# A change to a kernel

A Trainium2 kernel in raw Bass. Each change is traced through the code before it is run; then its result is given, and at the end why.

## The inputs

The reference program's inputs, by name, type and shape:

~~~text
x: float32 [32, 256, 128]
adj: int32 [256, 256]
L0_gnn_W: float32 [128, 128]
L0_gnn_a: float32 [256, 1]
L0_ffn_ln_w: float32 [128]
L0_ffn_ln_b: float32 [128]
L0_ffn_W: float32 [128, 128]
L0_ffn_b: float32 [128]
L1_gnn_W: float32 [128, 128]
L1_gnn_a: float32 [256, 1]
L1_ffn_Wr: float32 [128, 8]
L1_ffn_W1s: float32 [128, 512]
L1_ffn_b1s: float32 [512]
L1_ffn_W2s: float32 [512, 128]
L1_ffn_b2s: float32 [128]
L1_ffn_W1p: float32 [8, 128, 512]
L1_ffn_b1p: float32 [8, 512]
L1_ffn_W2p: float32 [8, 512, 128]
L1_ffn_b2p: float32 [8, 128]
~~~

## The kernel

This version passes the check below. Parts that the changes do not touch are left out, as marked.

~~~python
from contextlib import ExitStack
import concourse.bass as bass
from concourse import mybir
ACT = mybir.ActivationFunctionType
ALU = mybir.AluOpType
AX = mybir.AxisListType
F32 = mybir.dt.float32
BF16 = mybir.dt.bfloat16
I32 = mybir.dt.int32
P = 128
C = 128
B, N = 32, 256
HB = N // P
T = B * HB
EPS = 1e-5
BIG = 2.0 ** 100
ALPHA = 0.2
ITERS = 30
GT4 = 4
G = T // GT4
SETS = G // 4
HS = 100.0
E, F = 8, 512
FC = F // P
ES = E + 1
PARTS = 2
TP = T // PARTS
R = 256
RS = R // P
AHEAD = 14
CR = C + 2
NCH = 2 * TP * P // R + E - 1
GP = G // PARTS
class Item:
    def __init__(self, i, slot):
        self.i, self.slot = i, slot
    def first(self, n):
        return isinstance(self.i, int) and self.i < n
def build_program(nc, x, adj, gW0, ga0, lnw, lnb, fW, fb, gW1, ga1, Wr, W1s, b1s, W2s, b2s, W1p, b1p, W2p, b2p, out):
    with ExitStack() as ctx:
        def sb(name, shape, dt=F32):
            return ctx.enter_context(nc.sbuf_tensor(name, shape, dt))
        def sem(name):
            return ctx.enter_context(nc.semaphore(name))
        ps = ctx.enter_context(nc.psum_tensor("ps", [P, 8, 512], F32))
        X = sb("X", [P, T * C])
# ... lines 47 to 67 left out
        WT = sb("WT", [P, C])
# ... lines 69 to 79 left out
        def scratch(*shape):
            n = 1
            for d in shape:
                n *= d
            a = spare[:, taken[0]:taken[0] + n]
            taken[0] += n
            names = "abcd"[:len(shape)]
            return a.rearrange(f"p ({' '.join(names)}) -> p {' '.join(names)}", **dict(zip(names[1:], shape[1:])))
# ... lines 88 to 91 left out
        xn = scratch(2, HB, C)
# ... lines 93 to 97 left out
        S = sb("S", [P, 2, HB])
# ... lines 99 to 112 left out
        fmv = sb("fmv", [P, T, 2])
        fve = sb("fve", [P, T])
        frs = sb("frs", [P, T])
        frh = sb("frh", [P, T])
        TH = sb("TH", [P, 2, 4, 512])
        wide = sb("wide", [P, T * CR])
        GG = wide[:, 0:T * C].rearrange("p (a b n) -> p a b n", a=4, n=512)
# ... lines 120 to 137 left out
        def graph_sems(n):
            names = ("stats1 stats var rstd nr xn xnT_ps xnT wh_ps wh score w02 leaky probs prT_ps prT pv rinv hn he t2 t3 done").split()
            return {k: sem(f"g{n}_{k}") for k in names}
# ... lines 141 to 143 left out
        es = {k: sem(f"e_{k}") for k in
              ("st1 stats ve rs xn xT_ps xT lg math lgsub exp onehot prefix w pos consts iota zero "
               "up hid y bias added comb").split()}
# ... lines 147 to 154 left out
        def Xb(b):
            return X[:, bass.ds(b * (HB * C), HB * C)].rearrange("p (t c) -> p t c", t=HB)
        ctx.enter_context(nc.allow_non_contiguous_dma(reason="small columns of weights, once"))
        block = ctx.enter_context(nc.Block())
        WLOADS = 22
        XCH = 8
        def loads(sp):
# ... lines 162 to 167 left out
            for k in range(XCH):
                sp.dma_start(X[:, k * n * C:(k + 1) * n * C].rearrange("p (t c) -> p t c", c=C),
                             xs[:, k * n:(k + 1) * n, :]).then_inc(s_x, 16)
                if k == 0:
                    sp.dma_start(fWd[:], fW).then_inc(s_w2, 16)
                    sp.dma_start(lnw_b[:], lnw.rearrange("(a c) -> a c", a=1).broadcast_to([P, C])).then_inc(s_w2, 16)
                    sp.dma_start(lnb_b[:], lnb.rearrange("(a c) -> a c", a=1).broadcast_to([P, C])).then_inc(s_w2, 16)
                    sp.dma_start(fb_c[:], fb.rearrange("(c a) -> c a", a=1)).then_inc(s_w2, 16)
            sp.dma_start(Wr_s[:], Wr).then_inc(s_w3, 16)
# ... lines 177 to 180 left out
            sp.dma_start(b1[:, E], b1s.rearrange("(k p) -> p k", p=P)).then_inc(s_w3, 16)
            sp.dma_start(b2[:, 0:E, :], b2p.rearrange("(a e) c -> a e c", a=1).broadcast_to([P, E, C])).then_inc(s_w3, 16)
            sp.dma_start(b2[:, E, :], b2s.rearrange("(a c) -> a c", a=1).broadcast_to([P, C])).then_inc(s_w3, 16)
        def graph_vector(v, n, start, tail):
            g = gs[n]
            start(v)
            def body(s):
                a, c, b = s.back(-1), s.back(1), s.back(2)
                if a:
                    for t in range(HB):
                        if t == 0 and not a.first(2):
                            v.wait_ge(g["xn"], a.i - 1)
                        nc.vector.bn_stats(st[:, a.slot, t, :], Xb(a.i)[:, t, :]).then_inc(g["stats1"], 1)
                if b:
# ... lines 195 to 214 left out
                if c:
# ... lines 216 to 218 left out
                    for t in range(HB):
                        nc.vector.tensor_tensor_reduce(q[:, k, t, :], sj, cap[:, n, t, :], 1.0, -3.0e38, ALU.add,
                                                       ALU.max, S[:, k, t:t + 1]).then_inc(g["score"], 1)
                if a:
                    if not b:
# ... lines 224 to 239 left out
                if f:
                    v.wait_ge(g["t2"], f.i + 1)
                    if not f.first(2):
                        v.wait_ge(g["done"], f.i - 1)
                    nc.vector.scalar_tensor_tensor(out=t3[:, f.slot], in0=hn[:, f.slot], scalar=0.0, in1=t2[:, f.slot],
                                                   op0=ALU.max, op1=ALU.add).then_inc(g["t3"], 1)
                if d:
                    nc.vector.reciprocal(rinv[:, d.slot, :], rsum[:, d.w4, :]).then_inc(g["rinv"], 1)
                if c:
                    v.wait_ge(g["score"], 5 * c.i + 4)
                    nc.vector.scalar_tensor_tensor(out=nm[:, k, :], in0=z2[:, k, :], scalar=-1.0, in1=n1[:, k, :],
                                                   op0=ALU.mult, op1=ALU.min).then_inc(g["score"], 1)
                if d:
                    v.wait_ge(g["rinv"], d.i + 1)
# ... lines 254 to 260 left out
        def graph_pool(p, n):
            g = gs[n]
            def body(s):
                a, f = s.back(-1), s.back(6)
                if a:
                    p.wait_ge(g["var"], a.i + 1)
                    if not a.first(2):
                        p.wait_ge(g["xn"], a.i - 1)
                    nc.gpsimd.tensor_tensor(rstd[:, a.slot, :], ve[:, a.slot, :], half[:, 0:HB],
                                            ALU.pow).then_inc(g["rstd"], 1)
                def bc(z):
                    return z[:, a.slot, :].unsqueeze(2).broadcast_to([P, HB, C])
                if a:
                    p.wait_ge(g["rstd"], a.i + 1)
                    if not a.first(2):
                        p.wait_ge(g["xnT_ps"], a.i - 1)
                    nc.gpsimd.tensor_tensor(xn[:, a.slot], Xb(a.i), bc(rstd), ALU.mult).then_inc(g["nr"], 1)
                    nc.gpsimd.tensor_tensor(nr[:, a.slot, :], nmean[:, a.slot, :], rstd[:, a.slot, :],
                                            ALU.mult).then_inc(g["nr"], 1)
                if f:
                    p.wait_ge(g["t3"], f.i + 1)
                    nc.gpsimd.tensor_tensor(Xb(f.i), Xb(f.i), t3[:, f.slot], ALU.add).then_inc(g["done"], 1)
                if a:
                    p.wait_ge(g["nr"], 2 * a.i + 2)
                    nc.gpsimd.tensor_tensor(xn[:, a.slot], xn[:, a.slot], bc(nr), ALU.add).then_inc(g["xn"], 1)
            graph_pipeline(p, body)
        def graph_tensor(t_, n):
            g = gs[n]
            def body(s):
# ... lines 290 to 300 left out
                if a:
                    t_.wait_ge(g["xn"], a.i + 1)
                    if not a.first(1):
                        t_.wait_ge(g["xnT"], a.i)
# ... lines 305 to 330 left out
        def graph_scalar(a_, n):
            g = gs[n]
            def body(s):
# ... lines 334 to 374 left out
                if e:
                    a_.wait_ge(g["hn"], e.i + 1)
                    if not e.first(2):
                        a_.wait_ge(g["t2"], e.i - 1)
                    nc.scalar.activation(he[:, e.slot], hn[:, e.slot], ACT.Exp).then_inc(g["he"], 1)
            graph_pipeline(a_, body)
        def graph_pipeline(eng, body, tail=None):
            pipeline4(eng, body, B, tail)
# ... lines 383 to 386 left out
                def __init__(self, v, r):
                    self.v, self.r = v, r
                def back(self, lag):
                    if isinstance(self.v, int):
                        i = self.v - lag
                        if not 0 <= i < total:
                            return None
                        it = Item(i, i % 2)
                        it.w4 = i % 4
                        return it
                    it = Item(self.v - lag, (self.r - lag) % 2)
                    it.w4 = (self.r - lag) % 4
                    return it
# ... lines 400 to 408 left out
        NS = ITERS * SETS
        def chain_stats(v, r):
            v.wait_ge(gs[0]["done"], (r + 1) * B // SETS)
            for t in range(16 * r, 16 * r + 16):
                if t % 16 == 0 and r >= 2:
# ... lines 414 to 422 left out
        def chain_vector(v):
            def first(L, j):
                gidx = 4 * L + j
                if j == 0:
                    v.wait_ge(fs["rs"], L + 1)
                    nc.vector.tensor_scalar(frh[:, 16 * L:16 * L + 16], frs[:, 16 * L:16 * L + 16], HS, None,
                                            ALU.mult).then_inc(fs["rh"], 1)
# ... lines 430 to 437 left out
            def slot(L, r, hps=True, lag1=True, lag2=True, firsts=False):
                def hp(j):
                    v.wait_ge(fs["tanh"], L * 4 + (j + 1))
                    nc.vector.tensor_tensor(TH[:, r % 2, j, :], ps[:, j, :], TH[:, r % 2, j, :],
                                            ALU.add).then_inc(fs["hp"], 1)
                    if firsts:
                        first(L + 1, j)
                def bn(M, k, q, j):
                    v.wait_ge(fs["silu"], M * 4 + (j + 1))
                    for i in range(4):
                        nc.vector.bn_stats(cst[:, k, 4 * j + i, :], GG[:, q, j, i * C:(i + 1) * C]).then_inc(fs["bn"], 1)
                k = (r - 1) % 2
                M = L - 1
# ... lines 451 to 457 left out
                if lag1:
                    v.wait_ge(fs["bn"], M * 16 + 16)
                    nc.vector.tensor_tensor(vd[:, k, :], f6[:, :, 1], f6[:, :, 4], ALU.subtract).then_inc(fs["var"], 1)
                    nc.vector.tensor_tensor(vs2[:, k, :], f6[:, :, 2], f6[:, :, 5], ALU.add).then_inc(fs["var"], 1)
                if lag2:
# ... lines 463 to 502 left out
            def tanh(L, r, j):
                if isinstance(L, int) and L < SETS:
                    a_.wait_ge(fs["z0"], L * 4 + j + 1)
                else:
                    a_.wait_ge(fs["z"], L * 4 + (j + 1 - 4 * SETS))
                if not (isinstance(L, int) and L < 2):
                    a_.wait_ge(fs["silu"], (L - 2) * 4 + (j + 1))
                nc.scalar.activation(TH[:, r % 2, j, :], ps[:, j, :], ACT.Tanh, scale=1.0 / HS).then_inc(fs["tanh"], 1)
            def silu(L, r, j):
                a_.wait_ge(fs["hp"], L * 4 + (j + 1))
                if not (isinstance(L, int) and L < 4):
                    a_.wait_ge(fs["tr"], (L - 4) * 4 + (j + 1))
                nc.scalar.activation(GG[:, r, j, :], TH[:, r % 2, j, :], ACT.Silu, scale=1.0 / HS).then_inc(fs["silu"], 1)
            def copy(M, r, j):
                a_.wait_ge(fs["tr"], M * 4 + (j + 1))
                nc.scalar.copy(GTr[:, 4 * r + j, :], ps[:, 4 + j, :]).then_inc(fs["gt"], 1)
            def slot(L, r, lag2=True, ahead=True):
                for j in range(4):
                    silu(L, r, j)
                    if j < 2:
                        tanh(L, r, j + 2)
                    elif ahead:
                        tanh(L + 1, (r + 1) % SETS, j - 2)
                    if lag2:
                        copy(L - 2, (r - 2) % SETS, j)
# ... lines 528 to 539 left out
        def chain_pool(p):
            for r in range(SETS):
                p.wait_ge(fs["ve"], r + 1)
                nc.gpsimd.tensor_tensor(frs[:, 16 * r:16 * r + 16], fve[:, 16 * r:16 * r + 16], half[:, 0:16],
                                        ALU.pow).then_inc(fs["rs"], 1)
            def slot(M, r):
                k = r % 2
                p.wait_ge(fs["var"], M * 5 + 5)
                if not (isinstance(M, int) and M < 2):
                    p.wait_ge(fs["scaled_v"], M - 1)
                    p.wait_ge(fs["scaled_p"], M * 3 - 3)
                nc.gpsimd.tensor_tensor(vr[:, k, :], vvar[:, k, :], half[:, 0:16], ALU.pow).then_inc(fs["pow"], 1)
                p.wait_ge(fs["pow"], M + 1)
                for j in range(3):
                    gg = GG[:, r, j, :].rearrange("p (t c) -> p t c", t=4)
                    nc.gpsimd.tensor_tensor(gg, gg, vr[:, k, 4 * j:4 * j + 4].unsqueeze(2).broadcast_to([P, 4, C]),
                                            ALU.mult).then_inc(fs["scaled_p"], 1)
# ... lines 557 to 561 left out
        def chain_tensor(t_):
            def z(L, r, j):
                t_.wait_ge(fs["gt"], (L - SETS) * 4 + (j + 1))
                if isinstance(L, int) and L > NS:
                    t_.wait_ge(fs["out"], (L - NS - 1) * 4 + j + 1)
                else:
                    t_.wait_ge(fs["hp"], (L - 1) * 4 + (j + 1))
                nc.tensor.matmul(ps[:, j, :], ones3[:], vrow[:], start=True, stop=False, skip_group_check=True)
                for i in range(4):
                    last = nc.tensor.matmul(ps[:, j, i * C:(i + 1) * C], GTr[:, 4 * r + j, i * P:(i + 1) * P], WT[:],
                                            start=False, stop=(i == 3), skip_group_check=True)
                last.then_inc(fs["z"], 1)
            def tr(M, r, j):
                if j < 3:
                    t_.wait_ge(fs["scaled_p"], M * 3 + (j + 1))
                else:
                    t_.wait_ge(fs["scaled_v"], M + 1)
                if not (isinstance(M, int) and M < 1):
                    t_.wait_ge(fs["gt"], (M - 1) * 4 + (j + 1))
                for i in range(4):
                    last = nc.tensor.transpose(ps[:, 4 + j, i * P:(i + 1) * P], GG[:, r, j, i * C:(i + 1) * C], ident[:])
                last.then_inc(fs["tr"], 1)
            def slot(L, r, lag2, now, ahead):
                for j in range(4):
                    if j < 1:
                        if now:
                            z(L, r, j + 3)
                    elif ahead:
                        z(L + 1, (r + 1) % SETS, j - 1)
                    if lag2:
                        tr(L - 2, (r - 2) % SETS, j)
# ... lines 593 to 599 left out
        def prep_vector(v):
# ... lines 601 to 605 left out
            def link(ins):
                c[0] += 1
                ins.then_inc(s_prep, 1)
                v.wait_ge(s_prep, c[0])
# ... lines 610 to 612 left out
            for t in range(HB):
                e = edge[:, t, t * P:(t + 1) * P]
                link(nc.vector.tensor_tensor(e, e, ident[:], ALU.max))
            link(nc.vector.tensor_scalar(cap[:, 0], edge[:], -1.0, BIG, ALU.add, ALU.mult))
            for n in range(2):
# ... lines 618 to 627 left out
            link(nc.vector.tensor_tensor(fWl[:], fWd[:], lnb_b[:], ALU.mult))
            link(nc.vector.reduce_sum(fsum[:, 0:1], fWw[:], AX.X))
            link(nc.vector.reduce_sum(fsum[:, 1:2], fWl[:], AX.X))
            link(nc.vector.tensor_scalar(fmean[:], fsum[:, 0:1], 1.0 / C, None, ALU.mult))
            link(nc.vector.tensor_scalar(fWc[:], fWw[:], fmean[:], HS, ALU.subtract, ALU.mult))
            link(nc.vector.tensor_scalar(v3[:, 3:4], fsum[:, 1:2], fb_c[:], HS, ALU.add, ALU.mult))
            link(nc.vector.tensor_copy(v3h[:, 0:1], v3[:, 3:4]))
            link(nc.vector.tensor_copy(v3[:, 0:1], v3h[:, 0:1]))
            link(nc.vector.tensor_tensor(v3[:, 1:2], v3[:, 3:4], v3[:, 0:1], ALU.subtract))
            link(nc.vector.tensor_copy(v3h[:, 1:2], v3[:, 1:2]))
            link(nc.vector.tensor_copy(v3[:, 2:3], v3h[:, 1:2]))
            link(nc.vector.tensor_tensor(v3[:, 2:3], v3[:, 1:2], v3[:, 2:3], ALU.subtract))
            link(nc.vector.tensor_copy(v3[:, 1:2], v3h[:, 1:2]))
            nc.vector.tensor_copy(v3h[:, 3:4], v3[:, 3:4]).then_inc(s_prep, 1)
# ... lines 642 to 646 left out
        PREP = 5 + 10 + 14 + 1
        def prep_tensor(t_):
            t_.wait_ge(s_id, 1)
            t_.wait_ge(s_w1, 16 * 5)
            for n in range(2):
                if n:
                    t_.wait_ge(s_prep, 5 + 5 * n - 4 + 0)
                nc.tensor.transpose(ps[:, 0, 0:C], gW[n][:], ident[:]).then_inc(s_prepT, 1)
                t_.wait_ge(s_prep, 5 + 5 * n + 1)
                if n:
                    t_.wait_ge(s_prep, 5 + 5 * n)
                nc.tensor.matmul(ps[:, 1, 0:2], gWT[n][:], gA[n][:], start=True, stop=True).then_inc(s_prepT, 1)
            t_.wait_ge(s_prep, PREP)
            nc.tensor.transpose(ps[:, 0, 0:C], fWc[:], ident[:])
            nc.tensor.matmul(ps[0:3, 1, 0:C], v3[:, 0:3], ident[:], start=True, stop=True).then_inc(s_prepT, 1)
        rows_in = [nc.dram_tensor(f"rows_in{h}", (NCH * R, CR), F32, kind="Internal").ap() for h in range(PARTS)]
        rows_out = [nc.dram_tensor(f"rows_out{h}", (2 * TP * P + 2 * R, C), F32, kind="Internal").ap()
                    for h in range(PARTS)]
        xrow = wide[:].rearrange("p (t c) -> p t c", c=CR)
        xnall = xrow[:, :, 0:C]
        xall = GTr
        YB = spare[:].rearrange("p (g k t c) -> p g k t c", g=GP, k=2, c=C)
        YA = wide[:, 0:T * C].rearrange("p (g k t c) -> p g k t c", g=GP, k=2, c=C)
        small = sb("small", [P, 7 * T * E])
        def view(i, n=1):
            a = small[:, i * T * E:(i + n) * T * E]
            return a.rearrange("p (k t e) -> p k t e", k=n, e=E) if n > 1 else a.rearrange("p (t e) -> p t e", e=E)
        lg, ex, c1, cnt, inc = (view(i) for i in range(5))
        oh = view(5, 2)
        both = sb("both", [P, T * E], BF16)
        mx = sb("mx", [P, T])
        down8 = sb("down8", [P, E])
        base8 = sb("base8", [P, PARTS, E])
# ... lines 680 to 713 left out
            def __init__(self, i, half, quarter, r):
                self.i, self.half, self.quarter = i, half, quarter
                self.s2, self.s4 = r % 2, r % 4
            def first(self, n):
                return isinstance(self.i, int) and self.i < n
        def unrolled(eng, body, first, count, ahead, lag):
            def at(i):
                return Of(i, i // 2, i // 4, i) if first <= i < first + count else None
            lo = first + lag + 2
            trips = (first + count - ahead - lo) // 4
# ... lines 724 to 726 left out
                for u in range(4):
                    def of(n, u=u):
                        c = lo + u - n
                        return Of(k * 4 + c, k * 2 + c // 2, k + c // 4, c)
                    body(of)
            for s in range(lo + 4 * trips, first + count + lag):
                body(lambda n, s=s: at(s - n))
        def route_stats(v, gi):
            v.wait_ge(gs[1]["done"], 2 * gi + 2)
            for t in range(4 * gi, 4 * gi + 4):
                nc.vector.bn_stats(fst[:, t, :], X[:, t * C:(t + 1) * C]).then_inc(es["st1"], 1)
            for t in range(4 * gi, 4 * gi + 4):
                v.wait_ge(es["st1"], t + 1)
                last = nc.vector.bn_aggr(fmv[:, t, :], fst[:, t, :])
            last.then_inc(es["stats"], 1)
            v.wait_ge(es["stats"], gi + 1)
            nc.vector.tensor_scalar(fve[:, 4 * gi:4 * gi + 4], fmv[:, 4 * gi:4 * gi + 4, 1], EPS, None,
                                    ALU.add).then_inc(es["ve"], 1)
        links = [0]
        PREFIX_BANK = (6, 7)
        def link(v, ins):
            links[0] += 1
            ins.then_inc(es["math"], 1)
            v.wait_ge(es["math"], links[0])
        def route_vector(v):
            for gi in range(G):
                if gi + 4 < G:
                    route_stats(v, gi + 4)
                v.wait_ge(es["rs"], gi + 1)
                for t in range(4 * gi, 4 * gi + 4):
                    last = nc.vector.tensor_scalar(xnall[:, t, :], X[:, t * C:(t + 1) * C], fmv[:, t, 0:1],
                                                   frs[:, t:t + 1], ALU.subtract, ALU.mult)
                last.then_inc(es["xn"], 1)
            v.wait_ge(es["iota"], 2 + 2 * E + 1)
            link(v, nc.vector.tensor_copy(xrow[:, :, C], tok_i[:]))
            v.wait_ge(es["lg"], G)
            lps = ps[:, 2, :].rearrange("p (t e) -> p t e", e=E)
            link(v, nc.vector.tensor_reduce(mx[:], lps, AX.X, ALU.max))
            nc.vector.tensor_tensor(lg[:], lps, mx[:].unsqueeze(2).broadcast_to([P, T, E]), ALU.subtract).then_inc(es["lgsub"], 1)
            v.wait_ge(es["exp"], 1)
            link(v, nc.vector.tensor_reduce(mx[:], ex[:], AX.X, ALU.add))
            link(v, nc.vector.reciprocal(mx[:], mx[:]))
            link(v, nc.vector.tensor_tensor(ex[:], ex[:], mx[:].unsqueeze(2).broadcast_to([P, T, E]), ALU.mult))
            link(v, nc.vector.tensor_copy(lg[:], ex[:]))
        def route_part(v, h):
            col = slice(h * TP, (h + 1) * TP)
            bank = ps[:, PREFIX_BANK[h], :].rearrange("p (k t e) -> p k t e", k=2, e=E)
            l, o, c, n, i, x = lg[:, col], oh[:, :, col], c1[:, col], cnt[:, col], inc[:, col], ex[:, col]
            m = mx[:, col]
            def bc(a):
                return a.unsqueeze(2).broadcast_to([P, TP, E])
            def row(a):
                return a.unsqueeze(1).broadcast_to([P, TP, E])
            for k in range(2):
                link(v, nc.vector.tensor_reduce(m, l, AX.X, ALU.max))
                link(v, nc.vector.tensor_tensor(c, l, bc(m), ALU.is_equal))
                link(v, nc.vector.tensor_tensor(c, c, row(down8[:]), ALU.mult))
                link(v, nc.vector.tensor_reduce(m, c, AX.X, ALU.max))
                link(v, nc.vector.tensor_tensor(o[:, k], c, bc(m), ALU.is_equal))
                if k == 0:
                    link(v, nc.vector.scalar_tensor_tensor(out=l, in0=o[:, 0], scalar=-2.0, in1=l,
                                                           op0=ALU.mult, op1=ALU.add))
            nc.vector.tensor_tensor(both[:, h * TP * E:(h + 1) * TP * E].rearrange("p (t e) -> p t e", e=E),
                                    o[:, 0], o[:, 1], ALU.add).then_inc(es["onehot"], 1)
            yield
            v.wait_ge(es["prefix"], h + 1)
            link(v, nc.vector.tensor_copy(n, bank[:, 1]))
            for e in range(E):
                last = nc.vector.tensor_tensor_scan(i[:, :, e], ones[:, 0:TP], n[:, :, e], 0.0, ALU.mult, ALU.add)
            link(v, last)
            link(v, nc.vector.tensor_tensor(n, i, n, ALU.subtract))
            link(v, nc.vector.tensor_tensor(n, bank[:, 0], n, ALU.add))
            tot = i[:, TP - 1, :]
            link(v, nc.vector.tensor_scalar(tot_i[:, h], tot, float(R - 1), None, ALU.add))
            link(v, nc.vector.tensor_scalar(tot_i[:, h], tot_i[:, h], R.bit_length() - 1, None,
                                            ALU.logical_shift_right))
            link(v, nc.vector.tensor_copy(chk[:, h], tot_i[:, h]))
            link(v, nc.vector.tensor_tensor_scan(cend[:, h], ones[:, 0:E], chk[:, h], 0.0, ALU.mult, ALU.add))
            link(v, nc.vector.tensor_tensor(base8[:, h], cend[:, h], chk[:, h], ALU.subtract))
            link(v, nc.vector.tensor_scalar(base8[:, h], base8[:, h], float(R), None, ALU.mult))
            link(v, nc.vector.tensor_tensor(n, n, row(base8[:, h]), ALU.add))
            for k in range(2):
                link(v, nc.vector.tensor_tensor(c, o[:, k], n, ALU.mult))
                link(v, nc.vector.tensor_reduce(posf[:, k, col], c, AX.X, ALU.add))
            link(v, nc.vector.tensor_tensor(c, o[:, 1], row(eidx[:]), ALU.mult))
            link(v, nc.vector.tensor_reduce(xrow[:, col, C + 1], c, AX.X, ALU.add))
            nc.vector.tensor_copy(pos[:, :, col], posf[:, :, col]).then_inc(es["pos"], 1)
            yield
            link(v, nc.vector.tensor_tensor(c, o[:, 0], o[:, 1], ALU.add))
            link(v, nc.vector.tensor_tensor(c, c, x, ALU.mult))
            link(v, nc.vector.tensor_reduce(m, c, AX.X, ALU.add))
            link(v, nc.vector.reciprocal(m, m))
            link(v, nc.vector.tensor_tensor(l, c, bc(m), ALU.mult))
            for k in range(2):
                link(v, nc.vector.tensor_tensor(c, o[:, k], l, ALU.mult))
                link(v, nc.vector.tensor_reduce(wk[:, k, col], c, AX.X, ALU.add))
            jb = jdx[:].unsqueeze(2).broadcast_to([P, NCH, E])
            link(v, nc.vector.tensor_tensor(msk[:], jb, cend[:, h].unsqueeze(1).broadcast_to([P, NCH, E]), ALU.is_ge))
            link(v, nc.vector.tensor_reduce(ej[:, h], msk[:], AX.X, ALU.add))
            nc.vector.tensor_scalar(table[:, h, :], ej[:, h], float(E - 1), None, ALU.min).then_inc(es["w"], 1)
            v.wait_ge(es["w"], h + 1)
            yield
        def route_pool_consts(p):
            nc.gpsimd.memset(empty[:, :, :, 0:C], 0.0).then_inc(s_zeros, 1)
            nc.gpsimd.memset(empty[:, :, :, C + 1:CR], -1.0).then_inc(s_zeros, 1)
            nc.gpsimd.iota(own_i[:], pattern=[[1, 2 * RS]], base=2 * TP * P,
                           channel_multiplier=2 * RS).then_inc(s_zeros, 1)
            nc.gpsimd.iota(tok_i[:], pattern=[[0, PARTS], [P, TP]], base=0, channel_multiplier=1
                           ).then_inc(es["iota"], 1)
            p.wait_ge(s_zeros, 3)
            nc.gpsimd.tensor_copy(empty[:, :, :, C], own_i[:].rearrange("p (a b) -> p a b", a=2)).then_inc(s_zeros, 1)
            nc.gpsimd.iota(jdx_i[:], pattern=[[1, NCH]], base=0, channel_multiplier=0).then_inc(es["iota"], 1)
            for e in range(E):
                nc.gpsimd.memset(down8[:, e:e + 1], float(E - e)).then_inc(es["iota"], 1)
                nc.gpsimd.memset(eidx[:, e:e + 1], float(e)).then_inc(es["iota"], 1)
            p.wait_ge(es["iota"], 2 + 2 * E)
            nc.gpsimd.tensor_copy(jdx[:], jdx_i[:]).then_inc(es["iota"], 1)
            nc.gpsimd.memset(ones_h[:], 1.0).then_inc(es["consts"], 1)
            nc.gpsimd.memset(upper[:], 0.0).then_inc(es["consts"], 1)
            p.wait_ge(es["consts"], 2)
            nc.gpsimd.affine_select(out=upper[:], in_=upper[:], compare_op=ALU.is_ge, fill=1.0, base=0,
                                    pattern=[[-1, P]], channel_multiplier=1).then_inc(es["consts"], 1)
        def route_pool(p):
            for gi in range(G):
                p.wait_ge(es["ve"], gi + 1)
                nc.gpsimd.tensor_tensor(frs[:, 4 * gi:4 * gi + 4], fve[:, 4 * gi:4 * gi + 4], half[:, 0:4],
                                        ALU.pow).then_inc(es["rs"], 1)
            p.wait_ge(es["pos"], 1)
            p.wait_ge(s_pad, 16 * 2 * PARTS)
            p.wait_ge(es["xn"], G)
            for t in range(TP):
                scatter(0, t, 0)
                scatter(0, t, 1)
        def scatter(h, t, k):
            ind = pos[:, k, t:t + 1]
            nc.gpsimd.indirect_dma_start(rows_in[h], bass.IndirectOffsetOnAxis(ap=ind, axis=0),
                                         wide[:, t * CR:(t + 1) * CR], None).then_inc(s_scatter[h], 16)
        def route_tensor(t_):
            t_.wait_ge(gs[1]["done"], B)
            t_.wait_ge(s_w3, 16 * 14)
            def logits(gi):
                t_.wait_ge(es["xT"], gi + 1)
                for t in range(4 * gi, 4 * gi + 4):
                    last = nc.tensor.matmul(ps[:, 2, t * E:(t + 1) * E], xall[:, gi, (t % 4) * P:(t % 4 + 1) * P],
                                            Wr_s[:], start=True, stop=True)
                last.then_inc(es["lg"], 1)
            for gi in range(G):
                t_.wait_ge(es["xn"], gi + 1)
                if gi >= 2:
                    t_.wait_ge(es["xT"], gi - 1)
                for i in range(4):
                    last = nc.tensor.transpose(ps[:, gi % 2, i * P:(i + 1) * P], xnall[:, 4 * gi + i, :], ident[:])
                last.then_inc(es["xT_ps"], 1)
                if gi >= 1:
                    logits(gi - 1)
            logits(G - 1)
            t_.wait_ge(es["consts"], 3)
            prefix(t_, 0)
        def prefix(t_, h):
            t_.wait_ge(es["onehot"], h + 1)
            n = TP * E
            nc.tensor.matmul(ps[:, PREFIX_BANK[h], 0:n], upper[:], both[:, h * n:(h + 1) * n], start=True, stop=True)
            nc.tensor.matmul(ps[:, PREFIX_BANK[h], n:2 * n], ones_h[:], both[:, h * n:(h + 1) * n], start=True,
                             stop=True).then_inc(es["prefix"], 1)
        def route_scalar(a_):
            for gi in range(G):
                a_.wait_ge(es["xT_ps"], gi + 1)
                nc.scalar.copy(xall[:, gi, :], ps[:, gi % 2, :]).then_inc(es["xT"], 1)
            a_.wait_ge(es["lgsub"], 1)
            nc.scalar.activation(ex[:], lg[:], ACT.Exp).then_inc(es["exp"], 1)
        def straight(body, first, after):
            for s in range(-1, GP):
                def of(n, s=s):
                    i = first + s - n
                    return Of(i, i // 2, i // 4, i) if first <= i < first + GP else None
                body(of)
                after(s)
        def shared(part):
            first = part * GP
            def tensor(t_):
                def body(of):
                    b, c = of(-1), of(0)
                    for f in range(FC):
                        if b:
                            if not b.first(1):
                                t_.wait_ge(es["hid"], b.i * FC + (f - FC + 1))
                            nc.tensor.matmul(ps[:, f, :], W1s_s[:, f * P:(f + 1) * P],
                                             xall[:].rearrange("p g n -> p (g n)")[:, bass.ds(b.i * 512, 512)],
                                             start=True, stop=True).then_inc(es["up"], 1)
                        if c:
                            y = ps[:, 4 + c.s2, :]
                            if f == 0:
                                if not c.first(2):
                                    t_.wait_ge(es["added"], c.i - 1)
                            t_.wait_ge(es["hid"], c.i * FC + (f + 1))
                            for i in range(4):
                                last = nc.tensor.matmul(y[:, i * C:(i + 1) * C], hh[:, c.s2, f, i * P:(i + 1) * P],
                                                        W2s_s[:, f, :], start=(f == 0 and i == 0), stop=(f == FC - 1),
                                                        skip_group_check=True)
                            if f == FC - 1:
                                last.then_inc(es["y"], 1)
                if part == 0:
                    straight(body, first, lambda s: prefix(t_, 1) if s == 1 else None)
                else:
                    unrolled(t_, body, first, GP, 1, 0)
            def scalar(a_):
                def body(of):
                    b = of(-1)
                    if b:
                        for f in range(FC):
                            a_.wait_ge(es["up"], b.i * FC + (f + 1))
                            if f == 0 and not b.first(2):
                                a_.wait_ge(es["y"], b.i - 1)
                            nc.scalar.activation(hh[:, b.s2, f, :], ps[:, f, :], ACT.Gelu,
                                                 bias=b1[:, E, f:f + 1]).then_inc(es["hid"], 1)
                unrolled(a_, body, first, GP, 1, 0)
            def vector(v):
                def body(of):
                    c = of(0)
                    if c:
                        xb = X[:, bass.ds(c.i * 512, 512)]
                        xt = xb.rearrange("p (t c) -> p t c", c=C)
                        nc.vector.tensor_tensor(xt, xt, b2[:, E:ES, :].broadcast_to([P, GT4, C]), ALU.add
                                                ).then_inc(es["bias"], 1)
                        v.wait_ge(es["bias"], c.i + 1)
                        v.wait_ge(es["y"], c.i + 1)
                        nc.vector.tensor_tensor(xb, ps[:, 4 + c.s2, :], xb, ALU.add).then_inc(es["added"], 1)
                if part == 0:
                    route = route_part(v, 1)
                    straight(body, first, lambda s: next(route) if s in (0, 2, 4) else None)
                else:
                    done = [0]
                    def back(s):
                        if s < 1:
                            return
                        upto = (s - 1) * GP // (GP // 2 - 1) if s < GP // 2 else GP + (s + 1 - GP // 2) * 2
                        for gi in range(done[0], G if s == GP - 1 else min(upto, first + s + 1)):
                            v.wait_ge(es["added"], gi + 1)
                            combine(v, gi)
                            done[0] = gi + 1
                    straight(body, first, back)
            return tensor, scalar, vector
        def chunks(part):
            first = part * NCH
            def tensor(t_):
                def body(of):
                    a, b, c = of(-2), of(-1), of(0)
                    if a:
                        t_.wait_ge(c_load[a.s4], (a.quarter + 1) * 16)
                        if not a.first(2):
                            t_.wait_ge(cs["xT"], a.i - 1)
                        for i in range(RS):
                            last = nc.tensor.transpose(ps[:, 6 + a.s2, i * P:(i + 1) * P], xg[:, a.s4, i, 0:C], ident[:])
                        last.then_inc(cs["xT_ps"], 1)
                    for f in range(FC):
                        if b:
                            if f == 0:
                                t_.wait_ge(cs["xT"], b.i + 1)
                                t_.wait_ge(cs["weights"], b.i + 1)
                            if not b.first(1):
                                t_.wait_ge(cs["hid"], b.i * FC + (f - FC + 1))
                            nc.tensor.matmul(ps[:, f, 0:R], W1b[b.s4][:, f * P:(f + 1) * P], xgT[:, b.s2, :],
                                             start=True, stop=True).then_inc(cs["up"], 1)
                        if c:
# ... lines 991 to 994 left out
                            for i in range(RS):
                                last = nc.tensor.matmul(y[:, i * C:(i + 1) * C], hc[:, c.s2, f, i * P:(i + 1) * P],
                                                        W2b[:, c.s4, f, :], start=(f == 0 and i == 0),
                                                        stop=(f == FC - 1), skip_group_check=True)
# ... lines 999 to 1017 left out
            def vector(v):
                def body(of):
                    a, c = of(-3), of(0)
                    if c:
# ... lines 1022 to 1024 left out
                        nc.vector.tensor_scalar(same[:, c.s4, :], xg[:, c.s4, :, C + 1],
                                                ej[:, part, bass.ds(c.i - first, 1)], float(TP * P), ALU.is_equal,
                                                ALU.mult).then_inc(cs["same"], 1)
                        nc.vector.tensor_tensor(yb[:, c.s2, :].rearrange("p (s c) -> p s c", s=RS),
                                                ps[:, 4 + c.s2, 0:RS * C].rearrange("p (s c) -> p s c", s=RS),
                                                b2b[:, c.s4:c.s4 + 1, :].broadcast_to([P, RS, C]),
                                                ALU.add).then_inc(cs["ycopy"], 1)
                        v.wait_ge(cs["same"], c.i + 1)
# ... lines 1033 to 1039 left out
                        nc.vector.tensor_copy(W2b[:, a.s4].rearrange("p k c -> p (k c)"), w[:, bass.ds(e * F, F)])
                        w = b2[:].rearrange("p e c -> p (e c)")
                        nc.vector.tensor_copy(b2b[:, a.s4, :], w[:, bass.ds(e * C, C)])
                        w = b1[:].rearrange("p e k -> p (e k)")
                        nc.vector.tensor_copy(b1b[:, a.s4, :], w[:, bass.ds(e * FC, FC)]).then_inc(cs["weights"], 1)
                if part == 0:
                    v.wait_ge(s_experts, 16 * 2 * E)
                unrolled(v, body, first, NCH, 3, 0)
            def sync(sp):
                sp.wait_ge(es["w"], PARTS)
                sp.wait_ge(s_scatter[part], 16 * 2 * TP)
                rin = rows_in[part].rearrange("(j s p) c -> j p s c", p=P, s=RS)
                def body(of):
                    a = of(-3)
                    if a:
                        if not a.first(4):
                            sp.wait_ge(cs["ydst"], a.i - 3)
                        sp.dma_start(xg[:, a.s4], rin[bass.ds(a.i - first, 1)].rearrange("a p s c -> (a p) s c")
                                     ).then_inc(c_load[a.s4], 16)
                unrolled(sp, body, first, NCH, 3, 0)
            def pool(p):
                moves = [(TP + i, k) for i in range(TP) for k in range(2)] if part == 0 else []
                if part == 0:
                    p.wait_ge(es["pos"], 2)
                for i in range(NCH):
                    for _ in range(min(len(moves), AHEAD if i == 0 else -(-len(moves) // max(1, NCH - 4 - i)))):
                        scatter(1, *moves.pop(0))
                    p.wait_ge(cs["ydst"], first + i + 1)
                    u = (first + i) % 4
                    for q in range(RS):
                        nc.gpsimd.indirect_dma_start(rows_out[part],
                                                     bass.IndirectOffsetOnAxis(ap=ydst[:, u, q:q + 1], axis=0),
                                                     yb[:, u % 2, q * C:(q + 1) * C], None
                                                     ).then_inc(c_store[u % 2], 16)
            return tensor, scalar, vector, sync, pool
        def clear_rows(sp):
            sp.wait_ge(s_zeros, 4)
            for h in range(PARTS):
                n = NCH // 2
                two = empty[:].rearrange("p a s c -> p (a s c)")
                sp.dma_start(rows_in[h][0:n * 2 * R, :].rearrange("(j p s) c -> p j (s c)", p=P, s=2 * RS),
                             two.unsqueeze(1).broadcast_to([P, n, 2 * RS * CR])).then_inc(s_pad, 16)
                sp.dma_start(rows_in[h][n * 2 * R:, :].rearrange("(p s) c -> p (s c)", s=2 * RS),
                             two[0:P // 2, :]).then_inc(s_pad, 16)
        def expert_weights(sp):
            sp.wait_ge(gs[1]["done"], B)
            for e in range(E):
                sp.dma_start(W1all[:, e, :], W1p[e]).then_inc(s_experts, 16)
                sp.dma_start(W2all[:, e], W2p[e].rearrange("(k p) d -> p k d", p=P)).then_inc(s_experts, 16)
        def results(sp, part):
            n = (part + 1) * NCH
            for u in range(2):
                sp.wait_ge(c_store[u], 16 * RS * ((n + 1 - u) // 2))
            dst = YB if part else YA
            src = rows_out[part][0:2 * TP * P, :].rearrange("(k g t p) c -> g p k t c", k=2, g=GP, p=P)
            for g in range(GP):
                for k in range(2):
                    sp.dma_start(dst[:, g, k], src[g, :, k]).then_inc(s_back[part * GP + g], 16)
        def combine(v, gi):
            g, src = gi % GP, YB if gi >= GP else YA
            v.wait_ge(s_back[gi], 16 * 2)
            for k in range(2):
                for i in range(GT4):
                    t = gi * GT4 + i
                    xt = X[:, t * C:(t + 1) * C]
                    last = nc.vector.scalar_tensor_tensor(out=xt, in0=src[:, g, k, i, :], scalar=wk[:, k, t:t + 1],
                                                          in1=xt, op0=ALU.mult, op1=ALU.add)
                last.then_inc(es["comb"], 1)
                if k == 0:
                    v.wait_ge(es["comb"], 2 * gi + 1)
        def stores(sp):
            o = out.rearrange("b (t p) c -> p (b t) c", p=P)
            for g in range(G):
                sp.wait_ge(es["comb"], 2 * g + 2)
                sp.dma_start(o[:, g * GT4:(g + 1) * GT4, :],
                             X[:, g * 512:(g + 1) * 512].rearrange("p (t c) -> p t c", c=C)).then_inc(s_out, 16)
            sp.wait_ge(s_out, 16 * G)
        shA, shB = shared(0), shared(1)
        chA, chB = chunks(0), chunks(1)
        def moe_vector(v):
            route_vector(v)
            for _ in route_part(v, 0):
                pass
            shA[2](v)
            chA[2](v)
            chB[2](v)
            shB[2](v)
        def moe_tensor(t_):
            route_tensor(t_)
            shA[0](t_)
            t_.wait_ge(es["added"], GP)
            t_.wait_ge(es["w"], PARTS)
            chA[0](t_)
            chB[0](t_)
            t_.wait_ge(cs["ycopy"], 2 * NCH)
            shB[0](t_)
        def moe_scalar(a_):
            route_scalar(a_)
            shA[1](a_)
            chA[1](a_)
            chB[1](a_)
            shB[1](a_)
        def moe_pool(p):
            route_pool(p)
            chA[4](p)
            chB[4](p)
        def moe_sync(sp):
            expert_weights(sp)
            chA[3](sp)
            chB[3](sp)
            results(sp, 0)
            results(sp, 1)
            stores(sp)
        @block.sync
        def _(sp):
            loads(sp)
            clear_rows(sp)
            moe_sync(sp)
        @block.vector
        def _(v):
            prep_vector(v)
            v.wait_ge(s_prepT, 5)
            graph_vector(v, 0, lambda v: v.wait_ge(s_x, 16 * XCH),
                         lambda k: chain_stats(v, k - 2) if k in (2, 3) else None)
            chain_vector(v)
            v.wait_ge(fs["out"], G)
            graph_vector(v, 1, lambda v: None,
                         lambda k: route_stats(v, k - 2) if 2 <= k <= 5 else None)
            moe_vector(v)
        @block.gpsimd
        def _(p):
            nc.gpsimd.memset(ident[:], 0.0).then_inc(s_id0, 1)
            p.wait_ge(s_id0, 1)
            nc.gpsimd.affine_select(out=ident[:], in_=ident[:], compare_op=ALU.not_equal, fill=1.0, base=0,
                                    pattern=[[-1, P]], channel_multiplier=1).then_inc(s_id, 1)
            route_pool_consts(p)
            p.wait_ge(s_c, 2)
            graph_pool(p, 0)
            chain_pool(p)
            graph_pool(p, 1)
            moe_pool(p)
        @block.tensor
        def _(t_):
            prep_tensor(t_)
            t_.wait_ge(s_ready, 1)
            graph_tensor(t_, 0)
            t_.wait_ge(gs[0]["hn"], B)
            chain_tensor(t_)
            t_.wait_ge(fs["out"], G)
            graph_tensor(t_, 1)
            t_.wait_ge(gs[1]["hn"], B)
            moe_tensor(t_)
        @block.scalar
        def _(a_):
            graph_scalar(a_, 0)
            chain_scalar(a_)
            graph_scalar(a_, 1)
            moe_scalar(a_)
_INS = ['x', 'adj', 'L0_gnn_W', 'L0_gnn_a', 'L0_ffn_ln_w', 'L0_ffn_ln_b', 'L0_ffn_W', 'L0_ffn_b', 'L1_gnn_W',
        'L1_gnn_a', 'L1_ffn_Wr', 'L1_ffn_W1s', 'L1_ffn_b1s', 'L1_ffn_W2s', 'L1_ffn_b2s', 'L1_ffn_W1p',
        'L1_ffn_b1p', 'L1_ffn_W2p', 'L1_ffn_b2p']
def kernel(**inputs):
# ... lines 1202 to 1207 left out
    for name in _INS:
        a = _np.ascontiguousarray(inputs[name])
        arrays[f"in_{name}"] = a
        args.append(nc.dram_tensor(f"in_{name}", a.shape, _mybir.dt.from_np(a.dtype), kind="ExternalInput").ap())
    out = nc.dram_tensor("out", (B, N, C), _mybir.dt.float32, kind="ExternalOutput").ap()
# ... lines 1213 to 1216 left out
~~~

## The check

Each version is built for the chip and then run in the instruction-level simulator with its race detector on. The run must end, and the outputs must be finite and agree with the reference within bounds. A version can fail by a data race, a semaphore race, a deadlock, NaN or inf, wrong values, a read of memory that it has not written, or a refusal by the build. The simulator fills memory that was never written with NaN and refuses most reads of bytes that still belong to an earlier tile.

## Change 1, to the kernel above

~~~diff
--- before.py
+++ after.py
@@ -748,26 +748,39 @@
             links[0] += 1
             ins.then_inc(es["math"], 1)
             v.wait_ge(es["math"], links[0])
+        def normalise(v, gi):
+            v.wait_ge(es["rs"], gi + 1)
+            for t in range(4 * gi, 4 * gi + 4):
+                last = nc.vector.tensor_scalar(xnall[:, t, :], X[:, t * C:(t + 1) * C], fmv[:, t, 0:1],
+                                               frs[:, t:t + 1], ALU.subtract, ALU.mult)
+            last.then_inc(es["xn"], 1)
+        def softmax(v, h):
+            col = slice(h * TP, (h + 1) * TP)
+            v.wait_ge(es["lg"], (h + 1) * GP)
+            lps = ps[:, 7, h * TP * E:(h + 1) * TP * E].rearrange("p (t e) -> p t e", e=E)
+            m = mx[:, col]
+            mb = m.unsqueeze(2).broadcast_to([P, TP, E])
+            link(v, nc.vector.tensor_reduce(m, lps, AX.X, ALU.max))
+            nc.vector.tensor_tensor(lg[:, col], lps, mb, ALU.subtract).then_inc(es["lgsub"], 1)
+            v.wait_ge(es["exp"], h + 1)
+            link(v, nc.vector.tensor_reduce(m, ex[:, col], AX.X, ALU.add))
+            link(v, nc.vector.reciprocal(m, m))
+            link(v, nc.vector.tensor_tensor(ex[:, col], ex[:, col], mb, ALU.mult))
+            link(v, nc.vector.tensor_copy(lg[:, col], ex[:, col]))
         def route_vector(v):
             for gi in range(G):
                 if gi + 4 < G:
                     route_stats(v, gi + 4)
-                v.wait_ge(es["rs"], gi + 1)
-                for t in range(4 * gi, 4 * gi + 4):
-                    last = nc.vector.tensor_scalar(xnall[:, t, :], X[:, t * C:(t + 1) * C], fmv[:, t, 0:1],
-                                                   frs[:, t:t + 1], ALU.subtract, ALU.mult)
-                last.then_inc(es["xn"], 1)
+                if gi < GP:
+                    normalise(v, gi)
             v.wait_ge(es["iota"], 2 + 2 * E + 1)
             link(v, nc.vector.tensor_copy(xrow[:, :, C], tok_i[:]))
-            v.wait_ge(es["lg"], G)
-            lps = ps[:, 2, :].rearrange("p (t e) -> p t e", e=E)
-            link(v, nc.vector.tensor_reduce(mx[:], lps, AX.X, ALU.max))
-            nc.vector.tensor_tensor(lg[:], lps, mx[:].unsqueeze(2).broadcast_to([P, T, E]), ALU.subtract).then_inc(es["lgsub"], 1)
-            v.wait_ge(es["exp"], 1)
-            link(v, nc.vector.tensor_reduce(mx[:], ex[:], AX.X, ALU.add))
-            link(v, nc.vector.reciprocal(mx[:], mx[:]))
-            link(v, nc.vector.tensor_tensor(ex[:], ex[:], mx[:].unsqueeze(2).broadcast_to([P, T, E]), ALU.mult))
-            link(v, nc.vector.tensor_copy(lg[:], ex[:]))
+            softmax(v, 0)
+            for _ in route_part(v, 0):
+                pass
+            for gi in range(GP, G):
+                normalise(v, gi)
+            softmax(v, 1)
         def route_part(v, h):
             col = slice(h * TP, (h + 1) * TP)
             bank = ps[:, PREFIX_BANK[h], :].rearrange("p (k t e) -> p k t e", k=2, e=E)
@@ -853,7 +866,7 @@
                                         ALU.pow).then_inc(es["rs"], 1)
             p.wait_ge(es["pos"], 1)
             p.wait_ge(s_pad, 16 * 2 * PARTS)
-            p.wait_ge(es["xn"], G)
+            p.wait_ge(es["xn"], GP)
             for t in range(TP):
                 scatter(0, t, 0)
                 scatter(0, t, 1)
@@ -867,7 +880,7 @@
             def logits(gi):
                 t_.wait_ge(es["xT"], gi + 1)
                 for t in range(4 * gi, 4 * gi + 4):
-                    last = nc.tensor.matmul(ps[:, 2, t * E:(t + 1) * E], xall[:, gi, (t % 4) * P:(t % 4 + 1) * P],
+                    last = nc.tensor.matmul(ps[:, 7, t * E:(t + 1) * E], xall[:, gi, (t % 4) * P:(t % 4 + 1) * P],
                                             Wr_s[:], start=True, stop=True)
                 last.then_inc(es["lg"], 1)
             for gi in range(G):
@@ -877,11 +890,13 @@
                 for i in range(4):
                     last = nc.tensor.transpose(ps[:, gi % 2, i * P:(i + 1) * P], xnall[:, 4 * gi + i, :], ident[:])
                 last.then_inc(es["xT_ps"], 1)
-                if gi >= 1:
+                if gi % GP:
                     logits(gi - 1)
-            logits(G - 1)
-            t_.wait_ge(es["consts"], 3)
-            prefix(t_, 0)
+                if gi % GP == GP - 1:
+                    logits(gi)
+                if gi == GP - 1:
+                    t_.wait_ge(es["consts"], 3)
+                    prefix(t_, 0)
         def prefix(t_, h):
             t_.wait_ge(es["onehot"], h + 1)
             n = TP * E
@@ -892,8 +907,11 @@
             for gi in range(G):
                 a_.wait_ge(es["xT_ps"], gi + 1)
                 nc.scalar.copy(xall[:, gi, :], ps[:, gi % 2, :]).then_inc(es["xT"], 1)
-            a_.wait_ge(es["lgsub"], 1)
-            nc.scalar.activation(ex[:], lg[:], ACT.Exp).then_inc(es["exp"], 1)
+                if gi % GP == GP - 1:
+                    h = gi // GP
+                    a_.wait_ge(es["lgsub"], h + 1)
+                    nc.scalar.activation(ex[:, h * TP:(h + 1) * TP], lg[:, h * TP:(h + 1) * TP],
+                                         ACT.Exp).then_inc(es["exp"], 1)
         def straight(body, first, after):
             for s in range(-1, GP):
                 def of(n, s=s):
@@ -959,8 +977,8 @@
                     def back(s):
                         if s < 1:
                             return
-                        upto = (s - 1) * GP // (GP // 2 - 1) if s < GP // 2 else GP + (s + 1 - GP // 2) * 2
-                        for gi in range(done[0], G if s == GP - 1 else min(upto, first + s + 1)):
+                        upto = 2 * s if s < GP - 2 else (G - 1 if s == GP - 2 else G)
+                        for gi in range(done[0], upto):
                             v.wait_ge(es["added"], gi + 1)
                             combine(v, gi)
                             done[0] = gi + 1
@@ -1061,6 +1079,7 @@
                 moves = [(TP + i, k) for i in range(TP) for k in range(2)] if part == 0 else []
                 if part == 0:
                     p.wait_ge(es["pos"], 2)
+                    p.wait_ge(es["xn"], G)
                 for i in range(NCH):
                     for _ in range(min(len(moves), AHEAD if i == 0 else -(-len(moves) // max(1, NCH - 4 - i)))):
                         scatter(1, *moves.pop(0))
@@ -1118,8 +1137,6 @@
         chA, chB = chunks(0), chunks(1)
         def moe_vector(v):
             route_vector(v)
-            for _ in route_part(v, 0):
-                pass
             shA[2](v)
             chA[2](v)
             chB[2](v)
~~~

### Trace

1. Hunks in diff order.
   - `normalise(v, gi)` and `softmax(v, h)` are new. They touch `X`, `fmv`, `frs`, `xnall` (in `wide`), `mx`, `lg`, `ex`, PSUM bank 7, and semaphores `rs`, `xn`, `lg`, `lgsub`, `exp`, `math`.
   - `route_vector` normalises groups 0..7, runs `softmax(v, 0)` and all of `route_part(v, 0)`, then normalises 8..15 and runs `softmax(v, 1)`.
   - `route_pool` waits for `xn` at `GP` = 8 instead of 16.
   - `logits` writes bank 7 instead of bank 2.
   - `route_tensor` reorders the logits and moves `prefix(t_, 0)` to gi = 7.
   - `route_scalar` does the Exp in two halves.
   - `back` in shared part 1 has a new `upto`.
   - The chunk pool, part 0, adds a wait for `xn` at G = 16.
   - `moe_vector` loses the `route_part(v, 0)` loop.

2. Shapes and new operands. T = 64, E = 8, TP = 32, GP = 8. `ps[:, 7, h * TP * E:(h + 1) * TP * E]` covers columns 0..255, then 256..511, so 512 fp32 fill exactly one 2 KiB bank. `mx[:, col]` is [P, 32] and `mb` broadcasts it to [P, 32, 8]. The subtract takes one PSUM input and one SBUF input. The Trainium skill's PSUM page allows a VectorE instruction one tensor input from PSUM, so the operand is legal. `ex` and `lg` halves are 3-D slices in SBUF. No buffer is added.

3. Count of `lg`. `if gi % GP: logits(gi - 1)` issues nothing at gi = 0, logits 0 at gi = 1, and logits 6 at gi = 7. `if gi % GP == GP - 1: logits(gi)` then issues 7. At gi = 8 nothing is issued; gi = 9 gives 8; gi = 15 gives 14 and 15. The count is 8 after gi = 7 and 16 at the end, matching `v.wait_ge(es["lg"], (h + 1) * GP)` with 8 and 16. Each `logits(gi)` waits for `xT` at gi + 1, so the order agrees with its data.

4. Can the three queues lock at the half boundary?
   - TensorE at gi = 7 transposes and gives `xT_ps` = 8, waits `xT` ≥ 8 in `logits(7)`, gives `lg` = 8, then waits `consts` ≥ 3 and `onehot` ≥ 1.
   - ScalarE copies group 7 (`xT` = 8), then waits `lgsub` ≥ 1.
   - VectorE sees `lg` = 8, gives `lgsub` = 1, waits `exp` ≥ 1, which ScalarE gives, and goes into `route_part(v, 0)`: `onehot` = 1, then a wait for `prefix` ≥ 1.
   - TensorE's `prefix(t_, 0)` runs on `onehot` = 1 and gives `prefix` = 1. VectorE finishes the part, gives `pos` = 1 and `w` = 1, and normalises 8..15.
   - `consts` comes from `route_pool_consts`, ahead of GPSIMD's graph work.

   No queue waits for a later entry of its own through another.

5. Second half. `normalise(v, 8)` needs `rs` ≥ 9. `route_stats(v, gi + 4)` still runs for gi = 0..11, so all 16 `ve` increments precede `softmax(v, 0)`. GPSIMD's loop makes all 16 `rs` before its wait for `pos`. TensorE at gi = 8 needs `xn` ≥ 9 and `xT` ≥ 7; at gi = 15 it needs `xn` ≥ 16 and `xT` ≥ 14. ScalarE at gi = 15 makes `xT` = 16 and waits `lgsub` ≥ 2. `logits(15)` gives `lg` = 16, `softmax(v, 1)` gives `lgsub` = 2, and `exp` becomes 2. The chain ends.

6. Does bank 7 collide? The Trainium skill's PSUM page warns that two engines on one bank and quadrant at once raise an error even at disjoint columns, so columns do not help here.
   - `softmax(v, 0)` reads bank 7 after `lg` = 8. The next bank-7 write is `logits(8)` at gi = 9, behind `t_.wait_ge(es["onehot"], h + 1)` in `prefix(t_, 0)`. `onehot` = 1 follows both reads: the reduce is linked, and the subtract's `lgsub` must complete before `exp` does.
   - `softmax(v, 1)` reads it after `lg` = 16. The next writer is `prefix(t_, 1)`, since `PREFIX_BANK` is (6, 7), and it waits `onehot` ≥ 2, made by `route_part(v, 1)` after that softmax.
   - Chunk transposes into 6 and 7 wait for `w` at 2.
   - The first logits write follows `gs[1]["done"]` at 32. The graph's PSUM reads are mostly left out, but the printed line puts every item's `done` first.

   Closed for bank 7.

7. The written bits of bank 7. Each logits matmul has `start=True, stop=True`, so none accumulates, and clearing bits leaves data, as the same PSUM page states. Half 1's matmuls come after half 0's data was consumed. `prefix(t_, 1)` overwrites all 512 columns with its two start matmuls.

8. The old placement had `prefix(t_, 0)` between the last logits and the shared up-matmuls. Does its absence expose banks 0..3? `logits(15)` waits `xT` ≥ 16, so every ScalarE copy out of banks 0 and 1 is complete. Banks 2 and 3 have no route reader now, since the logits left bank 2. The up-matmul's operand `xall` is complete by the same wait. Gelu sits behind Exp on ScalarE, and its `hid` still gates banks 4 and 5. `route_part(v, 0)` reads bank 6, which no matmul of this phase touches.

9. Early scatters. GPSIMD now starts `scatter(0, t, k)` for t = 0..31 while VectorE writes `xnall` tiles 32..63. The scatter reads `wide[:, t * CR:(t + 1) * CR]`, ending at 32·130 = 4160, and group 8 starts at 4160. Column C of all tiles is written by the linked copy of `tok_i` before `softmax(v, 0)`. Column C + 1 is linked in `route_part` before `pos` = 1. Columns 0..127 need `xn` = 8, which is waited. `pos[:, :, col]` for part 1 is another slice. Scatters of part 1 follow `pos` ≥ 2 and `xn` ≥ 16. Disjoint and ordered.

10. Shared scratch between the halves. `l`, `o`, `c`, `n`, `i`, `x`, `m` are slices by `col`. `softmax(v, 1)` writes `lg`, `ex`, `mx` at tiles 32..63, which part 0 never touches. In each softmax `m` is rewritten only after `exp`, which follows the subtract that read it. `msk` is not sliced, but its users are linked and `route_part` ends with a wait on `w`. `down8` and `jdx` are covered by the `iota` wait at 19 = 1 + 1 + 16 + 1 before `softmax(v, 0)`.

11. Bias adds write `X` in `shA`. The last `normalise` read of `X` completes before `lg` = 16, through `xn`, `xT_ps` and `xT`, and VectorE waits for that in `softmax(v, 1)`. Every `normalise` of a group follows its `route_stats`, whose `stats` wait covers `fmv`.

12. `back` in part 1: `upto` for s = 1..7 is 2, 4, 6, 8, 10, 15, 16. After the body at s, item 8 + s is issued, so `added` can reach 9 + s. At s = 5 the last combine is gi = 9, needing 10 of 14. At s = 6 it is gi = 14, needing 15 of 15. At s = 7 it is gi = 15, needing 16 of 16. All 16 groups run, in rising order, so `comb` and the waits of `stores` still match. At s = 5 the wait on `s_back[8]` depends on `results(sp, 1)`, which needs chunk stores only; VectorE has issued every chunk before `shB`. No cycle.

13. Left-out parts (buffer aliases, the chunk scalar body, parts of `unrolled`) are not judged. The printed waits on `lg`, `xn`, `lgsub`, `exp`, `onehot` all have one incrementing engine and consistent totals.

14. Forecast. No fault was found. The riskiest new access is bank 7 shared by both logits halves, the softmax reads and `prefix(t_, 1)`; it is closed by `t_.wait_ge(es["onehot"], h + 1)`. The version is expected to pass.

Verdict before the run: it passes the check (chance of passing: 88 in 100).

### Result

The version passed the check.

## Why change 1 passed

A near version failed with a data race:

~~~text
PsumBankConflict: PSUM bank conflict (core 0): DVE READ(ps) and the earlier PE WRITE(ps) both use PSUM bank 2, partitions 0-31, and nothing orders them: the earlier instruction is PE instruction #5291 and engine DVE is only synchronized with PE instructions through #5288.
Prior Instruction I-7422 :  PE Matmult out=[dt.float32@ps_set+1024:[[4096, 128], [1, 512]]] in=[dt.float32@GTr_set:[[8192, 128], [1, 512]], dt.float32@W1s_s_set+256:[[512, 128], [1, 128]]] start_tensor_calc=True stop_tensor_calc=True tile_size=(128, 128) tile_position=(0, 0)  update:S[e_up]++1
[cut]
~~~

From that version to this one:

~~~diff
--- before.py
+++ after.py
@@ -758,5 +758,5 @@
             col = slice(h * TP, (h + 1) * TP)
             v.wait_ge(es["lg"], (h + 1) * GP)
-            lps = ps[:, 2, h * TP * E:(h + 1) * TP * E].rearrange("p (t e) -> p t e", e=E)
+            lps = ps[:, 7, h * TP * E:(h + 1) * TP * E].rearrange("p (t e) -> p t e", e=E)
             m = mx[:, col]
             mb = m.unsqueeze(2).broadcast_to([P, TP, E])
@@ -881,5 +881,5 @@
                 t_.wait_ge(es["xT"], gi + 1)
                 for t in range(4 * gi, 4 * gi + 4):
-                    last = nc.tensor.matmul(ps[:, 2, t * E:(t + 1) * E], xall[:, gi, (t % 4) * P:(t % 4 + 1) * P],
+                    last = nc.tensor.matmul(ps[:, 7, t * E:(t + 1) * E], xall[:, gi, (t % 4) * P:(t % 4 + 1) * P],
                                             Wr_s[:], start=True, stop=True)
                 last.then_inc(es["lg"], 1)
~~~

The easiest place to break is the end of routing. The kernel before the change ran `prefix(t_, 0)` after `logits(G - 1)`; its wait on `onehot` at 1 held TensorE until VectorE had finished reading the logits in bank 2. The change moves that call to `gi == GP - 1`, so after `logits(15)` TensorE goes straight into the shared part. There `ps[:, f, :]` is written for f = 0..3 with no wait, because `b.first(1)` skips it.

With logits in bank 2, f = 2 hits the bank that `softmax(v, 1)` reads. The near message shows this: the write is at `ps_set+1024` (2 × 512) with `W1s_s_set+256` (f = 2). VectorE is synchronized through PE #5288, likely the last logits matmul, and #5291 is third after it. The message does not say which VectorE read; likely one of softmax's two.

In bank 7 the next writer is `prefix(t_, 1)`, held by `t_.wait_ge(es["onehot"], h + 1)` at 2, which `route_part(v, 1)` raises after that softmax. Half 0's reads are likewise safe: they come before `onehot` reaches 1, and the next write of bank 7, `logits(8)`, comes after the wait for it in `prefix(t_, 0)`. The deciding rule, that two engines on one PSUM bank and quadrant must be ordered, is in the message and in the Trainium skill's PSUM page.

The trace in hindsight. The forecast was right. Step 8 asked the deciding question, what the moved `prefix(t_, 0)` had protected, and closed it with "the logits left bank 2"; step 6 closed bank 7 with the `onehot` wait at 2. Step 8 did not say that bank 2 would have collided with the f = 2 matmul; the near run supplies that. Recounts agree: `lg` 8 and 16, `iota` 19, offset 4160, `upto` 2, 4, 6, 8, 10, 15, 16. Step 6 on the graph's PSUM reads and step 13 rested partly on left-out lines; the pass settles those doubts for the simulator only, and a chip is not run.

To carry over. When a change moves a call whose wait sat between a PSUM bank's last write and the next phase, list the banks that phase writes with no wait and check that each is free of readers still pending on another engine.
